# A change to a kernel

A Trainium2 kernel in raw Bass. Each change is traced through the code before it is run; then its result is given, and at the end why.

## The inputs

From the reference program:

~~~python
kernel_name = 'mk_xattn_seq_d1_seqx_r2_da25b8'
~~~

The reference program's inputs, by name, type and shape:

~~~text
x: float32 [4, 2048, 512]
ctx_1024: float32 [4, 77, 512]
mask_BxSxS2_bk1: bool [4, 2048, 77]
L0_xattn_wq: float32 [512, 512]
L0_xattn_wk: float32 [512, 512]
L0_xattn_wv: float32 [512, 512]
L0_xattn_wo: float32 [512, 512]
L0_xattn_gamma: float32 [512]
L0_xattn_beta: float32 [512]
~~~

## The kernel

This version passes the check below.

~~~python
import numpy as np
import concourse.bass as bass
from concourse import mybir
from contextlib import ExitStack
P = 128
NB, LQ, D, H, HD, LK = 4, 2048, 512, 16, 32, 77
KT = D // P
T = NB * LQ // P
NBLK = T // 4
TB = LQ // P
GW = 4 * LK
NG = 4
HH = H // 2
KM = 64
KR = 16
VC = (0, P, 3 * LK, NB * LK)
SCALE = float(np.float32(1.0) / np.sqrt(np.float32(HD)))
EPS = 1e-5
MASKED = -3.0e38
XR = 2
NX = 3
YS = 2
STEPS = [(t, 4) for t in range(0, T - 4, 4)] + [(T - 4, 2), (T - 2, 2)]
STEP_OF = {t + r: e for e, (t, n) in enumerate(STEPS) for r in range(n)}
E = len(STEPS)
PARTS = [(1, 0), (1, 1), (0, 0), (0, 1)]
VALUES = {t: STEP_OF[t - 5] for t in range(5, T - 4, 4)}
LAG = 6
LAST = T - 8
VFIN = T - 6
def slot(o):
    return o % 2 if o < LAST else 2 + o - LAST
def consts(o):
    return 3 * o if o < VFIN else 3 * VFIN + 2 * (o - VFIN)
def cross_attention_layernorm(nc, x, xT, ctxT, mask, wq, wk, wv, wo, gamma, beta, out):
    f32, f32r, u8 = mybir.dt.float32, mybir.dt.float32r, mybir.dt.uint8
    ALU = mybir.AluOpType
    ACT = mybir.ActivationFunctionType
    AX = mybir.AxisListType
    x_v = x.rearrange("(t p) d -> t p d", p=P)
    out_v = out.rearrange("(t p) d -> t p d", p=P)
    def w_v(w):
        return w.rearrange("(k p) n -> p k n", p=P)
    ctx = ExitStack()
    with ctx:
        def sb(name, shape, dt=f32):
            return ctx.enter_context(nc.sbuf_tensor(name, shape, dt))
        def sem(name):
            return ctx.enter_context(nc.semaphore(name))
        wqh = sb("wqh", [P, KT, D], f32r)
        wql = sb("wql", [P, KT, D], f32r)
        woh = sb("woh", [P, KT, D], f32r)
        wol = sb("wol", [P, KT, D], f32r)
        kh = sb("kh", [P, NG, NB, GW], f32r)
        kl = sb("kl", [P, NG, NB, GW], f32r)
        vm = sb("vm", [P, NB, 4, 2, HD])
        vr = sb("vr", [P, NB, 2, 2, HD])
        msk = sb("msk", [P, 2, TB, LK], u8)
        poison = sb("poison", [P, T])
        pf = sb("pf", [P, 2, TB])
        gam = sb("gam", [P, D])
        bet = sb("bet", [P, D])
        ident = sb("ident", [P, P])
        mhalf = sb("mhalf", [P, 1])
        xraw = sb("xraw", [P, NX, D])
        xh = sb("xh", [P, 2, KT, D], f32r)
        xl = sb("xl", [P, 2, KT, D], f32r)
        pr = sb("pr", [P, H, LK])
        pn = sb("pn", [P, 2, 5, P])
        nm = sb("nm", [P, 2, H])
        sm = sb("sm", [P, 2, H])
        rec = sb("rec", [P, 2, H])
        ptr = sb("ptr", [P, 2, 5, D])
        xres = sb("xres", [P, XR, D])
        st = sb("st", [P, 2 + T - LAST, 6])
        mv = sb("mv", [P, 2 + T - LAST, 2])
        rs = sb("rs", [P, 2 + T - LAST, 3])
        ql0 = sb("ql0", [P, NG, D], f32r)
        ql1 = sb("ql1", [P, NG, D], f32r)
        wv_sb = sb("wv_sb", [P, KT, D])
        with ExitStack() as start:
            def early(name, shape):
                return start.enter_context(nc.sbuf_tensor(name, shape, f32))
            wk_sb = early("wk_sb", [P, KT, D])
            wq_raw = early("wq_raw", [P, KT, D])
            wo_raw = early("wo_raw", [P, KT, D])
            ctx_sb = early("ctx_sb", [P, KT, D])[:, :, 0:NB * LK]
            vs = early("vs", [P, 3, 4, 2, 2, HD])
        qh0 = sb("qh0", [P, NG, D], f32r)
        qh1 = sb("qh1", [P, NG, D], f32r)
        ah = sb("ah", [P, NG, D], f32r)
        al = sb("al", [P, NG, D], f32r)
        z = sb("z", [P, 2, D])
        y = sb("y", [P, YS, D])
        qh, ql = (qh0, qh1), (ql0, ql1)
        def x_of(n):
            return (xraw[:, n] if n < NX else ptr[:, 0, 4, :] if n < KT else wo_raw[:, n - KT, :] if n < 2 * KT
                    else xraw[:, (n - 2 * KT) % NX])
        def x_arrived(n):
            return (d_x[n], 16) if n < 2 * KT else (d_xt[(n - 2 * KT) % NX], 16 * ((n - 2 * KT) // NX + 1))
        def z_of(o):
            return z[:, o % 2] if o < VFIN else wv_sb[:, o - VFIN] if o < VFIN + KT else xraw[:, o - VFIN - KT]
        def y_of(o):
            return y[:, o % YS] if o < LAST else z_of(o)
        bank = [ctx.enter_context(nc.psum_tensor(f"bank{i}", [P, 512], f32)) for i in range(8)]
        SB, PTB, AVB, MB = bank[0:2], bank[2:4], bank[4:6], bank[6:8]
        d_k = [sem(f"d_k{k}") for k in range(KT)]
        d_wq = [sem(f"d_wq{k}") for k in range(KT)]
        d_wv, d_wo = (sem(n) for n in ("d_wv", "d_wo"))
        d_vm = [sem(f"d_vm{i}") for i in range(2)]
        d_msk, d_gb = [sem(f"d_msk{i}") for i in range(2)], sem("d_gb")
        d_x = [sem(f"d_x{n}") for n in range(2 * KT)]
        d_xt = [sem(f"d_xt{i}") for i in range(NX)]
        d_xr = [sem(f"d_xr{i}") for i in range(XR)]
        d_y = [sem(f"d_y{i}") for i in range(YS)]
        d_end, d_xe = sem("d_end"), sem("d_xe")
        p_k, p_v, p_q, p_s, p_tp, p_pv, p_o = (
            sem(n) for n in ("p_k", "p_v", "p_q", "p_s", "p_tp", "p_pv", "p_o"))
        a_w, a_k, a_v, a_xh, a_qh, a_pt, a_exp, a_ah, a_ap = (
            sem(n) for n in ("a_w", "a_k", "a_v", "a_xh", "a_qh", "a_pt", "a_exp", "a_ah", "a_ap"))
        v_z, v_w, v_k, v_pf, v_ps, v_ql, v_st, v_max, v_sum, v_rec, v_al, v_res, v_bs, v_bn, v_y = (
            sem(n) for n in ("v_z", "v_w", "v_k", "v_pf", "v_ps", "v_ql", "v_st", "v_max", "v_sum", "v_rec",
                             "v_al", "v_res", "v_bs", "v_bn", "v_y"))
        g_z, g_vz, g_id, g_xl, g_wo, g_norm, g_c, g_ap, g_y = (
            sem(n) for n in ("g_z", "g_vz", "g_id", "g_xl", "g_wo", "g_norm", "g_c", "g_ap", "g_y"))
        misc = [("q", i) for i in range(2)]
        for t in range(T - 4):
            misc += [("o", t - LAG)] if t >= LAG else []
            misc += [("v", VALUES[t])] if t in VALUES else []
            misc += [("q", t + 4)]
        misc += [("o", T - 10), ("o", T - 9), ("v", E - 3), ("o", T - 8), ("o", T - 7), ("o", T - 6), ("v", E - 2), ("o", T - 5),
                 ("o", T - 4), ("v", E - 1), ("o", T - 3), ("o", T - 2), ("o", T - 1)]
        place = {use: n for n, use in enumerate(misc)}
        def misc_bank(use):
            return AVB[use[1] - 2] if use in (("q", 2), ("q", 3)) else MB[place[use] % 2]
        def misc_free(pe, use):
            n = place[use] - 2
            if n < 0:
                return
            kind, i = misc[n]
            if kind == "q":
                pe.wait_ge(v_ql, i + 1)
            elif kind == "o":
                pe.wait_ge(v_res, i + 1)
            else:
                pe.wait_ge(v_al, 4 * i + 2)
        def av_bank(e, part):
            return {(1, 0): PTB[1], (1, 1): misc_bank(("v", e)), (0, 0): AVB[0], (0, 1): AVB[1]}[part]
        def columns(e):
            t, n = STEPS[e]
            return slice((t % 4) * P, (t % 4 + n) * P)
        block = ctx.enter_context(nc.Block())
        @block.sync
        def _(sp):
            for k in range(KT):
                sp.dma_start(ctx_sb[:, k, :], ctxT[:, k, :]).then_inc(d_k[k], 16)
                sp.dma_start(wk_sb[:, k, :], w_v(wk)[:, k, :]).then_inc(d_k[k], 16)
            def load_slice(n):
                if n >= 2 * KT:
                    sp.wait_ge(g_xl, n - NX + 1 if n >= 2 * KT + NX else n - 2 * KT + 1)
                sp.dma_start(x_of(n), xT[n // KT, :, n % KT, :]).then_inc(x_arrived(n)[0], 16)
            def load_res(t):
                if t >= XR:
                    sp.wait_ge(v_res, t - XR + 1)
                sp.dma_start(xres[:, t % XR], x_v[t]).then_inc(d_xr[t % XR], 16)
            def load_mask(b):
                if b >= 2:
                    sp.wait_ge(v_st, NG * TB * (b - 1))
                    sp.wait_ge(v_ps, b - 1)
                sp.dma_start(msk[:, b % 2].rearrange("p t k -> p (t k)"),
                             mask[:, b * TB * LK:(b + 1) * TB * LK]).then_inc(d_msk[b % 2], 16)
            def place_v(b):
                for i in range(3):
                    lo, hi = max(0, VC[i] - b * LK), min(LK, VC[i + 1] - b * LK)
                    n, at = min(hi, KM) - lo, lo + b * LK - VC[i]
                    if n > 0:
                        for e in range(2):
                            sp.dma_start(vm[KM * e + lo:KM * e + lo + n, b].rearrange("p s h d -> p s (h d)"),
                                         vs[at:at + n, i, :, e].rearrange("p s h d -> p s (h d)")).then_inc(d_vm[b > 0], 16)
                    if lo < hi == LK:
                        for e in range(2):
                            for s in range(4):
                                row = KM * e + KR * s + KR
                                sp.dma_start(vr[row + KM - LK:row, b, :, s % 2, :],
                                             vs[at + KM - lo:at + LK - lo, i, s, e]).then_inc(d_vm[b > 0], 16)
            for k in range(KT):
                sp.dma_start(wq_raw[:, k, :], w_v(wq)[:, k, :]).then_inc(d_wq[k], 16)
                load_slice(k)
            sp.dma_start(wv_sb[:], w_v(wv)).then_inc(d_wv, 16)
            for n in range(4, 8):
                load_slice(n)
            load_mask(0)
            for n in range(8, 11):
                load_slice(n)
            sp.wait_ge(g_xl, 2 * KT)
            sp.dma_start(wo_raw[:], w_v(wo)).then_inc(d_wo, 16)
            load_mask(1)
            sp.dma_start(gam[:], gamma.partition_broadcast(P)).then_inc(d_gb, 16)
            sp.dma_start(bet[:], beta.partition_broadcast(P)).then_inc(d_gb, 16)
            for t in range(XR):
                load_res(t)
            for t in range(T + LAG):
                if t >= 1 and t + 10 < 4 * NBLK:
                    load_slice(t + 10)
                if t == 1:
                    sp.wait_ge(g_vz, 1)
                if 1 <= t <= 3:
                    sp.wait_ge(a_v, t)
                    for b in ((0,), (1, 2), (3,))[t - 1]:
                        place_v(b)
                if t in (TB + 1, 2 * TB + 1):
                    load_mask(t // TB + 1)
                o = t - LAG - 2
                if 0 <= o < LAST:
                    sp.wait_ge(g_y, o + 1)
                    sp.dma_start(out_v[o], y_of(o)).then_inc(d_y[o % YS], 16)
                if 0 <= t - LAG < VFIN - XR:
                    load_res(t - LAG + XR)
                if t == T - 8:
                    sp.wait_ge(g_xl, 4 * NBLK)
                    for o in range(VFIN, T):
                        sp.dma_start(z_of(o), x_v[o]).then_inc(d_xe, 16)
            for o in range(LAST, T):
                if o < VFIN:
                    sp.wait_ge(g_y, o + 1)
                else:
                    sp.wait_ge(v_y, 2 * (o - VFIN + 1))
                sp.dma_start(out_v[o], y_of(o)).then_inc(d_end, 16)
            for i in range(YS):
                sp.wait_ge(d_y[i], 16 * len(range(i, LAST, YS)))
            sp.wait_ge(d_end, 16 * (T - LAST))
        @block.tensor
        def _(pe):
            for k in range(KT):
                pe.wait_ge(d_k[k], 32)
                for g in range(NG):
                    mm = nc.tensor.matmul(bank[g][:, 0:NB * LK], wk_sb[:, k, g * P:(g + 1) * P], ctx_sb[:, k, :],
                                          start=(k == 0), stop=(k == KT - 1))
                    if k == KT - 1:
                        mm.then_inc(p_k, 1)
            def project_v(i):
                if i == 0:
                    pe.wait_ge(d_wv, 16)
                if i < 2:
                    pe.wait_ge(v_ql, i + 3)
                else:
                    pe.wait_ge(a_v, 1)
                for k in range(KT):
                    last = nc.tensor.matmul(AVB[i % 2][0:VC[i + 1] - VC[i], :], ctx_sb[:, k, VC[i]:VC[i + 1]], wv_sb[:, k, :],
                                            start=(k == 0), stop=(k == KT - 1))
                last.then_inc(p_v, 1)
            def project_q_slice(i, k):
                blk, m = i // 4, i % 4
                for n, (w, s) in enumerate(((wqh, xh), (wqh, xl), (wql, xh))):
                    last = nc.tensor.matmul(misc_bank(("q", i))[:], w[:, k, m * P:(m + 1) * P], s[:, blk % 2, k, :],
                                            start=(k == 0 and n == 0), stop=(k == KT - 1 and n == 2))
                if k == KT - 1:
                    last.then_inc(p_q, 1)
            def project_q(i):
                if i >= 4:
                    misc_free(pe, ("q", i))
                    pe.wait_ge(g_xl, 4 * (i // 4 + 1))
                for k in range(KT):
                    project_q_slice(i, k)
            def scores(t, groups):
                blk, r = t // 4, t % 4
                for g in groups:
                    i = NG * t + g
                    if t == 0:
                        pe.wait_ge(v_k, 4 * g + 4)
                    pe.wait_ge(v_ql, 4 * blk + g + 1)
                    if i >= 2:
                        pe.wait_ge(v_st, i - 1)
                    o = SB[i % 2][:, 0:GW]
                    for n, (w, s) in enumerate(((qh, kh), (qh, kl), (ql, kh))):
                        last = nc.tensor.matmul(o, w[blk % 2][:, g, r * P:(r + 1) * P], s[:, g, t // TB, :],
                                                start=(n == 0), stop=(n == 2))
                    last.then_inc(p_s, 1)
            def transpose_p(t, half, after=None):
                n = 2 * t + half
                pe.wait_ge(g_norm, n + 1)
                if n >= 1:
                    pe.wait_ge(a_pt, n)
                for s in range(4):
                    last = nc.tensor.transpose(PTB[0][:, s * P:(s + 1) * P], pn[:, half, s, :], ident[:])
                last.then_inc(p_tp, 1)
                if after is not None:
                    pe.wait_ge(v_al, 4 * after + 1)
                nc.tensor.transpose(PTB[1][:, 0:P], pn[:, half, 4, :], ident[:]).then_inc(p_tp, 1)
            def weigh_v(e):
                t, n = STEPS[e]
                b, cols = t // TB, columns(e)
                misc_free(pe, ("v", e))
                if e == 0:
                    pe.wait_ge(d_vm[0], 10 * 16)
                    pe.wait_ge(a_v, 3)
                else:
                    pe.wait_ge(v_al, 4 * e)
                for half in range(2):
                    pe.wait_ge(a_pt, 2 * (t + n - 1) + half + 1)
                    for s in range(4):
                        j = (s + 2 * half) % 4
                        for gi in range(2):
                            rows = slice(KM * gi, KM * gi + KM)
                            nc.tensor.matmul(av_bank(e, (half, gi))[HD * j:HD * (j + 1), 0:n * P], vm[rows, b, s, half, :],
                                             ptr[rows, half, s, cols], start=True, stop=False)
                for half, gi in PARTS:
                    for a in range(2):
                        rows, j = slice(KM * gi + HD * a, KM * gi + HD * (a + 1)), (a + half) % 2
                        mm = nc.tensor.matmul(av_bank(e, (half, gi))[2 * HD * j:2 * HD * (j + 1), 0:n * P],
                                              vr[rows, b, half, :, :].rearrange("p s d -> p (s d)"),
                                              ptr[rows, half, 4, cols], start=False, stop=True)
                    mm.then_inc(p_pv, 1)
            def project_o(t):
                r = t % 4
                misc_free(pe, ("o", t))
                o = misc_bank(("o", t))
                n = 0
                if t == 0:
                    pe.wait_ge(g_wo, 2 * KT)
                    pe.wait_ge(d_vm[1], 32 * 16)
                for i, (half, gi) in enumerate(PARTS):
                    k = 2 * half + gi
                    pe.wait_ge(v_al, 4 * STEP_OF[t] + i + 1)
                    for w, s in ((ah, woh), (ah, wol), (al, woh)):
                        last = nc.tensor.matmul(o[:], w[:, k, r * P:(r + 1) * P], s[:, k, :],
                                                start=(n == 0), stop=(n == 3 * KT - 1))
                        n += 1
                last.then_inc(p_o, 1)
            for k in range(KT):
                pe.wait_ge(v_w, k + 1)
                pe.wait_ge(g_xl, k + 1)
                project_q_slice(0, k)
                project_q_slice(1, k)
            project_q(2)
            project_q(3)
            for t in range(T - 4):
                scores(t, (0, 1))
                if t == 0:
                    project_v(0)
                if t == 1:
                    pe.wait_ge(g_id, 2)
                if t >= LAG:
                    project_o(t - LAG)
                if t in VALUES:
                    weigh_v(VALUES[t])
                    scores(t, (2, 3))
                    if t < LAG:
                        project_q(t + 4)
                    transpose_p(t - 1, 0, after=VALUES[t])
                else:
                    if t >= 1:
                        transpose_p(t - 1, 0)
                    scores(t, (2, 3))
                if 1 <= t < 3:
                    project_v(t)
                if t >= LAG or t not in VALUES:
                    project_q(t + 4)
                if t >= 1:
                    transpose_p(t - 1, 1)
            scores(T - 4, (0, 1))
            project_o(T - 10)
            transpose_p(T - 5, 0)
            scores(T - 4, (2, 3))
            project_o(T - 9)
            transpose_p(T - 5, 1)
            scores(T - 3, (0, 1))
            weigh_v(E - 3)
            scores(T - 3, (2, 3))
            transpose_p(T - 4, 0, after=E - 3)
            project_o(T - 8)
            transpose_p(T - 4, 1)
            scores(T - 2, (0, 1))
            project_o(T - 7)
            transpose_p(T - 3, 0)
            scores(T - 2, (2, 3))
            project_o(T - 6)
            transpose_p(T - 3, 1)
            scores(T - 1, (0, 1))
            weigh_v(E - 2)
            project_o(T - 5)
            scores(T - 1, (2, 3))
            transpose_p(T - 2, 0, after=E - 2)
            transpose_p(T - 2, 1)
            project_o(T - 4)
            transpose_p(T - 1, 0)
            transpose_p(T - 1, 1)
            weigh_v(E - 1)
            project_o(T - 3)
            project_o(T - 2)
            project_o(T - 1)
        @block.scalar
        def _(act):
            def keep(dst, src):
                return nc.scalar.activation(dst, src, ACT.Copy)
            def keep_x(n):
                act.wait_ge(*x_arrived(n))
                if n // KT >= 2:
                    act.wait_ge(p_q, 4 * (n // KT - 1))
                keep(xh[:, n // KT % 2, n % KT, :], x_of(n)).then_inc(a_xh, 1)
            def keep_q(i):
                blk, m = i // 4, i % 4
                act.wait_ge(p_q, i + 1)
                if i == 4:
                    act.wait_ge(v_w, KT)
                if blk >= 2:
                    act.wait_ge(p_s, 4 * NG * (blk - 1))
                keep(qh[blk % 2][:, m, :], misc_bank(("q", i))[:]).then_inc(a_qh, 1)
            def keep_pt(t, half):
                n = 2 * t + half
                cols = slice((t % 4) * P, (t % 4 + 1) * P)
                act.wait_ge(p_tp, 2 * n + 1)
                if t >= 4:
                    act.wait_ge(p_pv, 4 * STEP_OF[t // 4 * 4 - 4] + 4)
                keep(ptr[:, half, 0:4, cols], PTB[0][:].rearrange("p (c q) -> p c q", c=4))
                act.wait_ge(p_tp, 2 * n + 2)
                keep(ptr[:, half, 4, cols], PTB[1][:, 0:P]).then_inc(a_pt, 1)
            def exps(t, half):
                act.wait_ge(v_max, 2 * t + half + 1)
                for h in range(HH * half, HH * half + HH):
                    s = pr[:, h, :]
                    last = nc.scalar.activation(s, s, ACT.Exp, bias=nm[:, t % 2, h:h + 1], scale=1.0)
                last.then_inc(a_exp, 1)
            def keep_a(e):
                t, n = STEPS[e]
                if e == 0:
                    act.wait_ge(g_wo, 2 * KT)
                for i, part in enumerate(PARTS):
                    act.wait_ge(p_pv, 4 * e + i + 1)
                    if t >= 4:
                        act.wait_ge(p_o, t + n - 4)
                    keep(ah[:, 2 * part[0] + part[1], columns(e)], av_bank(e, part)[:, 0:n * P]).then_inc(a_ah, 1)
            def standardise(o):
                e = slot(o)
                act.wait_ge(g_c, consts(o) + 3)
                if YS <= o < LAST:
                    act.wait_ge(d_y[o % YS], 16 * (o // YS))
                nc.scalar.activation(y_of(o), z_of(o), ACT.Identity, bias=rs[:, e, 2:3],
                                     scale=rs[:, e, 1:2]).then_inc(a_ap, 1)
            def keep_k(g):
                act.wait_ge(p_k, g + 1)
                for j in range(4):
                    rows = slice(32 * j, 32 * j + 32)
                    nc.scalar.activation(kh[rows, g, :, j * LK:(j + 1) * LK],
                                         bank[g][rows, 0:NB * LK].rearrange("p (b k) -> p b k", b=NB), ACT.Copy,
                                         scale=SCALE).then_inc(a_k, 1)
            def keep_v(i):
                n = VC[i + 1] - VC[i]
                act.wait_ge(p_v, i + 1)
                keep(vs[0:n, i].rearrange("p s e h d -> p (s e h d)"), AVB[i % 2][0:n, :]).then_inc(a_v, 1)
            for k in range(KT):
                act.wait_ge(d_wq[k], 16)
                keep(wqh[:, k, :], wq_raw[:, k, :]).then_inc(a_w, 1)
                keep_x(k)
            act.wait_ge(v_z, 1)
            keep_k(0)
            keep_k(1)
            keep_q(0)
            keep_q(1)
            keep_k(2)
            keep_x(4)
            keep_q(2)
            keep_k(3)
            keep_x(5)
            keep_q(3)
            for n in range(6, 8):
                keep_x(n)
            for t in range(T - 4):
                if t >= 1:
                    keep_q(t + 3)
                if t >= 2:
                    keep_pt(t - 2, 1)
                if 1 <= t and t + 8 < 4 * NBLK:
                    keep_x(t + 8)
                if t > LAG:
                    standardise(t - LAG - 1)
                exps(t, 0)
                if t == 0:
                    keep_x(8)
                if t < 3:
                    keep_v(t)
                if t in VALUES:
                    keep_a(VALUES[t])
                if t >= 1:
                    keep_pt(t - 1, 0)
                exps(t, 1)
            keep_q(T - 1)
            keep_pt(T - 6, 1)
            standardise(T - 11)
            exps(T - 4, 0)
            keep_pt(T - 5, 0)
            exps(T - 4, 1)
            keep_pt(T - 5, 1)
            standardise(T - 10)
            exps(T - 3, 0)
            keep_a(E - 3)
            keep_pt(T - 4, 0)
            exps(T - 3, 1)
            standardise(T - 9)
            keep_pt(T - 4, 1)
            exps(T - 2, 0)
            keep_pt(T - 3, 0)
            exps(T - 2, 1)
            standardise(T - 8)
            keep_pt(T - 3, 1)
            exps(T - 1, 0)
            keep_a(E - 2)
            keep_pt(T - 2, 0)
            exps(T - 1, 1)
            standardise(T - 7)
            keep_pt(T - 2, 1)
            keep_pt(T - 1, 0)
            keep_pt(T - 1, 1)
            keep_a(E - 1)
        @block.vector
        def _(dve):
            nc.vector.memset(kh[:].bitcast(f32), 0.0).then_inc(v_z, 1)
            def low_k(g):
                for j in range(4):
                    rows = slice(32 * j, 32 * j + 32)
                    dve.wait_ge(a_k, 4 * g + j + 1)
                    nc.vector.scalar_tensor_tensor(
                        out=kl[rows, g, :, j * LK:(j + 1) * LK],
                        in0=bank[g][rows, 0:NB * LK].rearrange("p (b k) -> p b k", b=NB), scalar=SCALE,
                        in1=kh[rows, g, :, j * LK:(j + 1) * LK].bitcast(f32), op0=ALU.mult,
                        op1=ALU.subtract).then_inc(v_k, 1)
            def mask_all(b):
                ts = slice(b * TB, (b + 1) * TB)
                nc.vector.tensor_reduce(pf[:, 0], msk[:, b % 2], AX.X, ALU.min).then_inc(v_pf, 1)
                dve.wait_ge(v_pf, 2 * b + 1)
                nc.vector.tensor_scalar(pf[:, 1], pf[:, 0], MASKED, 10.0, ALU.mult, ALU.mult).then_inc(v_pf, 1)
                dve.wait_ge(v_pf, 2 * b + 2)
                nc.vector.tensor_tensor(poison[:, ts], pf[:, 1], pf[:, 1], ALU.subtract).then_inc(v_ps, 1)
            def low_q(i):
                blk, m = i // 4, i % 4
                dve.wait_ge(a_qh, i + 1)
                nc.vector.tensor_tensor(ql[blk % 2][:, m, :], misc_bank(("q", i))[:],
                                        qh[blk % 2][:, m, :].bitcast(f32), ALU.subtract).then_inc(v_ql, 1)
            def mask_max(t, half):
                b = t // TB
                if half == 0:
                    dve.wait_ge(d_msk[b % 2], 16 * (b // 2 + 1))
                if t >= 1:
                    dve.wait_ge(g_norm, 2 * (t - 1) + half + 1)
                for g in (2 * half, 2 * half + 1):
                    i = NG * t + g
                    dve.wait_ge(p_s, i + 1)
                    nc.vector.scalar_tensor_tensor(
                        out=pr[:, 4 * g:4 * g + 4, :],
                        in0=msk[:, b % 2, t % TB, :].unsqueeze(1).broadcast_to([P, 4, LK]), scalar=MASKED,
                        in1=SB[i % 2][:, 0:GW].rearrange("p (h k) -> p h k", h=4),
                        op0=ALU.mult, op1=ALU.add).then_inc(v_st, 1)
                dve.wait_ge(v_st, NG * t + 2 * half + 2)
                nc.vector.tensor_reduce(nm[:, t % 2, HH * half:HH * half + HH], pr[:, HH * half:HH * half + HH, :],
                                        AX.X, ALU.max, negate=True).then_inc(v_max, 1)
            def row_sums(t, half):
                hs = slice(HH * half, HH * half + HH)
                n = 2 * t + half + 1
                dve.wait_ge(a_exp, n)
                nc.vector.tensor_reduce(sm[:, t % 2, hs], pr[:, hs, :], AX.X, ALU.add).then_inc(v_sum, 1)
                dve.wait_ge(v_sum, n)
                nc.vector.reciprocal(rec[:, t % 2, hs], sm[:, t % 2, hs]).then_inc(v_rec, 1)
            def low_a(e, parts):
                n, cols = STEPS[e][1], columns(e)
                for i in parts:
                    g = 2 * PARTS[i][0] + PARTS[i][1]
                    dve.wait_ge(a_ah, 4 * e + i + 1)
                    nc.vector.tensor_tensor(al[:, g, cols], av_bank(e, PARTS[i])[:, 0:n * P],
                                            ah[:, g, cols].bitcast(f32), ALU.subtract).then_inc(v_al, 1)
            def residual(o):
                e = slot(o)
                dve.wait_ge(p_o, o + 1)
                if o < VFIN:
                    dve.wait_ge(d_xr[o % XR], 16 * (o // XR + 1))
                else:
                    dve.wait_ge(d_xe, 16 * (T - VFIN))
                if 2 <= o < VFIN:
                    dve.wait_ge(a_ap, o - 1)
                nc.vector.tensor_tensor(z_of(o), misc_bank(("o", o))[:], xres[:, o % XR, :] if o < VFIN else z_of(o),
                                        ALU.add).then_inc(v_res, 1)
                dve.wait_ge(v_res, o + 1)
                nc.vector.bn_stats(st[:, e], z_of(o)).then_inc(v_bs, 1)
                dve.wait_ge(v_bs, o + 1)
                nc.vector.bn_aggr(mv[:, e], st[:, e]).then_inc(v_bn, 1)
            def finish_1(o):
                dve.wait_ge(v_bn, o + 1)
                nc.vector.scalar_tensor_tensor(out=y_of(o), in0=z_of(o), scalar=mv[:, slot(o), 0:1], in1=gam[:],
                                               op0=ALU.subtract, op1=ALU.mult).then_inc(v_y, 1)
            def finish_2(o):
                dve.wait_ge(v_y, 2 * (o - VFIN) + 1)
                dve.wait_ge(g_c, consts(o) + 2)
                nc.vector.scalar_tensor_tensor(out=y_of(o), in0=y_of(o), scalar=rs[:, slot(o), 1:2], in1=bet[:],
                                               op0=ALU.mult, op1=ALU.add).then_inc(v_y, 1)
            for k in range(KT):
                dve.wait_ge(a_w, k + 1)
                nc.vector.tensor_tensor(wql[:, k, :], wq_raw[:, k, :], wqh[:, k, :].bitcast(f32),
                                        ALU.subtract).then_inc(v_w, 1)
            dve.wait_ge(g_z, 1)
            low_k(0)
            low_k(1)
            low_q(0)
            low_q(1)
            low_k(2)
            low_q(2)
            low_k(3)
            low_q(3)
            for t in range(T - 4):
                if t >= 1:
                    row_sums(t - 1, 1)
                if t in VALUES:
                    low_q(t + 3)
                mask_max(t, 0)
                if t >= 1 and t not in VALUES:
                    low_q(t + 3)
                if t in VALUES:
                    if t >= LAG:
                        residual(t - LAG)
                    low_a(VALUES[t], (0, 1))
                mask_max(t, 1)
                row_sums(t, 0)
                if t in VALUES:
                    low_a(VALUES[t], (2, 3))
                elif t >= LAG:
                    residual(t - LAG)
                if t % TB == 2:
                    mask_all(t // TB)
            row_sums(T - 5, 1)
            mask_max(T - 4, 0)
            low_q(T - 1)
            mask_max(T - 4, 1)
            row_sums(T - 4, 0)
            residual(T - 10)
            row_sums(T - 4, 1)
            mask_max(T - 3, 0)
            residual(T - 9)
            low_a(E - 3, (0, 1))
            mask_max(T - 3, 1)
            row_sums(T - 3, 0)
            low_a(E - 3, (2, 3))
            row_sums(T - 3, 1)
            mask_max(T - 2, 0)
            residual(T - 8)
            mask_max(T - 2, 1)
            row_sums(T - 2, 0)
            residual(T - 7)
            row_sums(T - 2, 1)
            mask_max(T - 1, 0)
            residual(T - 6)
            low_a(E - 2, (0, 1, 2, 3))
            mask_max(T - 1, 1)
            row_sums(T - 1, 0)
            residual(T - 5)
            finish_1(T - 6)
            row_sums(T - 1, 1)
            finish_2(T - 6)
            finish_1(T - 5)
            residual(T - 4)
            finish_2(T - 5)
            finish_1(T - 4)
            low_a(E - 1, (0, 1, 2, 3))
            finish_2(T - 4)
            residual(T - 3)
            finish_1(T - 3)
            residual(T - 2)
            finish_2(T - 3)
            finish_1(T - 2)
            residual(T - 1)
            finish_2(T - 2)
            finish_1(T - 1)
            finish_2(T - 1)
        @block.gpsimd
        def _(pool):
            nc.gpsimd.memset(kl[:].bitcast(f32), 0.0).then_inc(g_z, 1)
            nc.gpsimd.memset(mhalf[:], -0.5)
            nc.gpsimd.memset(ident[:], 0.0).then_inc(g_id, 1)
            pool.wait_ge(g_id, 1)
            nc.gpsimd.affine_select(out=ident[:], in_=ident[:], compare_op=ALU.not_equal, fill=1.0, base=0,
                                    pattern=[[-1, P]], channel_multiplier=1).then_inc(g_id, 1)
            nc.gpsimd.memset(vr[:], 0.0).then_inc(g_vz, 1)
            def low_x(n):
                pool.wait_ge(a_xh, n + 1)
                if n // KT >= 2:
                    pool.wait_ge(p_q, 4 * (n // KT - 1))
                nc.gpsimd.tensor_tensor(xl[:, n // KT % 2, n % KT, :], x_of(n),
                                        xh[:, n // KT % 2, n % KT, :].bitcast(f32), ALU.subtract).then_inc(g_xl, 1)
            def split_wo(k):
                pool.wait_ge(d_wo, 16)
                nc.gpsimd.tensor_copy(woh[:, k, :], wo_raw[:, k, :]).then_inc(g_wo, 1)
                pool.wait_ge(g_wo, 2 * k + 1)
                nc.gpsimd.tensor_tensor(wol[:, k, :], wo_raw[:, k, :], woh[:, k, :].bitcast(f32), ALU.subtract).then_inc(g_wo, 1)
            def normalise(t, half):
                hs = slice(HH * half, HH * half + HH)
                pool.wait_ge(v_rec, 2 * t + half + 1)
                if t >= 1:
                    pool.wait_ge(p_tp, 2 * (2 * (t - 1) + half) + 2)
                nc.gpsimd.tensor_tensor(pn[:, half, 0:4, :].rearrange("p s (e k) -> p (s e) k", e=2), pr[:, hs, 0:KM],
                                        rec[:, t % 2, hs].unsqueeze(2).broadcast_to([P, HH, KM]), ALU.mult)
                nc.gpsimd.tensor_tensor(pn[:, half, 4, :].rearrange("p (e s k) -> p s e k", e=2, s=4),
                                        pr[:, hs, LK - KR:LK].rearrange("p (s e) k -> p s e k", e=2),
                                        rec[:, t % 2, hs].rearrange("p (s e) -> p s e", e=2).unsqueeze(3)
                                        .broadcast_to([P, 4, 2, KR]), ALU.mult).then_inc(g_norm, 1)
            def deviation(o):
                e = slot(o)
                pool.wait_ge(v_ps, o // TB + 1)
                pool.wait_ge(v_bn, o + 1)
                if 2 <= o < LAST:
                    pool.wait_ge(a_ap, o - 1)
                nc.gpsimd.tensor_scalar(rs[:, e, 0:1], mv[:, e, 1:2], EPS, poison[:, o:o + 1], ALU.add,
                                        ALU.add).then_inc(g_c, 1)
                pool.wait_ge(g_c, consts(o) + 1)
                nc.gpsimd.tensor_tensor(rs[:, e, 1:2], rs[:, e, 0:1], mhalf[:], ALU.pow).then_inc(g_c, 1)
                if o < VFIN:
                    pool.wait_ge(g_c, consts(o) + 2)
                    nc.gpsimd.tensor_scalar(rs[:, e, 2:3], mv[:, e, 0:1], -1.0, rs[:, e, 1:2], ALU.mult,
                                            ALU.mult).then_inc(g_c, 1)
            def gain_and_shift(o):
                pool.wait_ge(a_ap, o + 1)
                nc.gpsimd.tensor_tensor(y_of(o), y_of(o), gam[:], ALU.mult).then_inc(g_ap, 1)
                pool.wait_ge(g_ap, o + 1)
                nc.gpsimd.tensor_tensor(y_of(o), y_of(o), bet[:], ALU.add).then_inc(g_y, 1)
            for n in range(8):
                low_x(n)
            for t in range(T - 4):
                if t > LAG:
                    deviation(t - LAG - 1)
                if t >= 1:
                    normalise(t - 1, 1)
                if t == LAG + 2:
                    pool.wait_ge(d_gb, 32)
                if t >= LAG + 2:
                    gain_and_shift(t - LAG - 2)
                if t + 8 < 4 * NBLK:
                    low_x(t + 8)
                normalise(t, 0)
                if 1 <= t <= KT:
                    split_wo(t - 1)
            deviation(T - 11)
            normalise(T - 5, 1)
            gain_and_shift(T - 12)
            normalise(T - 4, 0)
            deviation(T - 10)
            normalise(T - 4, 1)
            gain_and_shift(T - 11)
            deviation(T - 9)
            normalise(T - 3, 0)
            gain_and_shift(T - 10)
            normalise(T - 3, 1)
            deviation(T - 8)
            normalise(T - 2, 0)
            gain_and_shift(T - 9)
            normalise(T - 2, 1)
            deviation(T - 7)
            deviation(T - 6)
            normalise(T - 1, 0)
            deviation(T - 5)
            normalise(T - 1, 1)
            gain_and_shift(T - 8)
            deviation(T - 4)
            gain_and_shift(T - 7)
            deviation(T - 3)
            deviation(T - 2)
            deviation(T - 1)
def kernel(x, ctx_1024, mask_BxSxS2_bk1, L0_xattn_wq, L0_xattn_wk, L0_xattn_wv, L0_xattn_wo,
           L0_xattn_gamma, L0_xattn_beta):
    import concourse.bacc as bacc
    from concourse.bass_utils import run_bass_kernel_spmd
    nc = bacc.Bacc("TRN2", target_bir_lowering=False, num_devices=1, dynamic_dma_scratch_size=1024)
    c = np.ascontiguousarray
    x2 = np.asarray(x).reshape(NB * LQ, D)
    wo4 = np.asarray(L0_xattn_wo).reshape(2, 4, 2, HD, D).transpose(0, 2, 1, 3, 4)
    wo4 = np.stack([wo4[0], np.roll(wo4[1], 2, axis=1)])
    arrays = {
        "x": c(x2),
        "xT": c(x2.reshape(NBLK, 512, KT, P).transpose(0, 3, 2, 1)),
        "ctxT": c(np.asarray(ctx_1024).reshape(NB * LK, KT, P).transpose(2, 1, 0)),
        "mask": c(np.asarray(mask_BxSxS2_bk1).reshape(T, P, LK).transpose(1, 0, 2).reshape(P, T * LK)),
        "wq": c(L0_xattn_wq), "wk": c(L0_xattn_wk), "wv": c(np.asarray(L0_xattn_wv).reshape(D, 2, 4, 2, HD).transpose(0, 2, 3, 1, 4).reshape(D, D)), "wo": c(wo4.reshape(D, D)),
        "gamma": c(L0_xattn_gamma), "beta": c(L0_xattn_beta),
    }
    args = [nc.dram_tensor(n, a.shape, mybir.dt.from_np(a.dtype), kind="ExternalInput").ap() for n, a in arrays.items()]
    out = nc.dram_tensor("out", [NB * LQ, D], mybir.dt.float32, kind="ExternalOutput").ap()
    cross_attention_layernorm(nc, *args, out)
    r = run_bass_kernel_spmd(nc, [arrays], core_ids=[0])
    return r.results[0]["out"].reshape(NB, LQ, D)
~~~

## The check

Each version is built for the chip and then run in the instruction-level simulator with its race detector on. The run must end, and the outputs must be finite and agree with the reference within bounds. A version can fail by a data race, a semaphore race, a deadlock, NaN or inf, wrong values, a read of memory that it has not written, or a refusal by the build. The simulator fills memory that was never written with NaN and refuses most reads of bytes that still belong to an earlier tile. The race detector takes semaphore waits and drains, with what follows from them, as order. Queue order serves between TensorE's matmuls and transposes, except in the row-tile case below; on another engine it does not order a compute instruction's write after an earlier compute instruction's read, whatever the distance. It also counts as data races, when nothing orders them, two engines on one PSUM bank and 32-partition quadrant, reads included; two matmuls from different row tiles of one tiling mode into one bank and quadrant; and two Pool instructions in which different Q7 cores both read or both write the same 16 partitions, the cores being counted from each operand's start partition. A wait on an engine's compute instruction covers its earlier compute instructions. Most reads of SBUF or PSUM bytes last written under another tensor's name are refused, padding included.

## Change 1, to the kernel above

~~~diff
--- before.py
+++ after.py
@@ -9,6 +9,7 @@
 NBLK = T // 4
 TB = LQ // P
 GW = 4 * LK
+PW = 2 * LK
 NG = 4
 HH = H // 2
 KM = 64
@@ -52,7 +53,7 @@
         woh = sb("woh", [P, KT, D], f32r)
         wol = sb("wol", [P, KT, D], f32r)
         kh = sb("kh", [P, NG, NB, GW], f32r)
-        kl = sb("kl", [P, NG, NB, GW], f32r)
+        kd = sb("kd", [P, NG, 2, NB, PW], f32r)
         vm = sb("vm", [P, NB, 4, 2, HD])
         vr = sb("vr", [P, NB, 2, 2, HD])
         msk = sb("msk", [P, 2, TB, LK], u8)
@@ -63,43 +64,47 @@
         ident = sb("ident", [P, P])
         mhalf = sb("mhalf", [P, 1])
         xraw = sb("xraw", [P, NX, D])
-        xh = sb("xh", [P, 2, KT, D], f32r)
-        xl = sb("xl", [P, 2, KT, D], f32r)
+        with ExitStack() as split:
+            xh = split.enter_context(nc.sbuf_tensor("xh", [P, 2, KT, D], f32r))
+            xl = split.enter_context(nc.sbuf_tensor("xl", [P, 2, KT, D], f32r))
+        zt = sb("zt", [P, 4 * KT, D])
         pr = sb("pr", [P, H, LK])
         pn = sb("pn", [P, 2, 5, P])
         nm = sb("nm", [P, 2, H])
         sm = sb("sm", [P, 2, H])
         rec = sb("rec", [P, 2, H])
         ptr = sb("ptr", [P, 2, 5, D])
-        xres = sb("xres", [P, XR, D])
         st = sb("st", [P, 2 + T - LAST, 6])
         mv = sb("mv", [P, 2 + T - LAST, 2])
         rs = sb("rs", [P, 2 + T - LAST, 3])
         ql0 = sb("ql0", [P, NG, D], f32r)
         ql1 = sb("ql1", [P, NG, D], f32r)
-        wv_sb = sb("wv_sb", [P, KT, D])
         with ExitStack() as start:
             def early(name, shape):
                 return start.enter_context(nc.sbuf_tensor(name, shape, f32))
             wk_sb = early("wk_sb", [P, KT, D])
             wq_raw = early("wq_raw", [P, KT, D])
+            early("unused", [P, KT, D])
             wo_raw = early("wo_raw", [P, KT, D])
-            ctx_sb = early("ctx_sb", [P, KT, D])[:, :, 0:NB * LK]
+            wv_sb = early("wv_sb", [P, KT, D])
+            ctx_sb = early("ctx_sb", [P, KT, NB * LK])
             vs = early("vs", [P, 3, 4, 2, 2, HD])
-        qh0 = sb("qh0", [P, NG, D], f32r)
-        qh1 = sb("qh1", [P, NG, D], f32r)
+        qd = sb("qd", [P, NG, 2, D], f32r)
+        qn = sb("qn", [P, NG, D], f32r)
         ah = sb("ah", [P, NG, D], f32r)
         al = sb("al", [P, NG, D], f32r)
         z = sb("z", [P, 2, D])
         y = sb("y", [P, YS, D])
-        qh, ql = (qh0, qh1), (ql0, ql1)
+        xres = sb("xres", [P, XR, D])
+        ql = (ql0, ql1)
+        kt = ptr[:, 1].rearrange("p c q -> p (c q)")[:, 0:NG * NB * PW].rearrange("p (g b k) -> p g b k", g=NG, b=NB)
         def x_of(n):
             return (xraw[:, n] if n < NX else ptr[:, 0, 4, :] if n < KT else wo_raw[:, n - KT, :] if n < 2 * KT
                     else xraw[:, (n - 2 * KT) % NX])
         def x_arrived(n):
             return (d_x[n], 16) if n < 2 * KT else (d_xt[(n - 2 * KT) % NX], 16 * ((n - 2 * KT) // NX + 1))
         def z_of(o):
-            return z[:, o % 2] if o < VFIN else wv_sb[:, o - VFIN] if o < VFIN + KT else xraw[:, o - VFIN - KT]
+            return z[:, o % 2] if o < VFIN else zt[:, o - VFIN if o < VFIN + KT else o - VFIN + KT]
         def y_of(o):
             return y[:, o % YS] if o < LAST else z_of(o)
         bank = [ctx.enter_context(nc.psum_tensor(f"bank{i}", [P, 512], f32)) for i in range(8)]
@@ -113,6 +118,8 @@
         d_xt = [sem(f"d_xt{i}") for i in range(NX)]
         d_xr = [sem(f"d_xr{i}") for i in range(XR)]
         d_y = [sem(f"d_y{i}") for i in range(YS)]
+        d_kd = [sem(f"d_kd{g}") for g in range(NG)]
+        d_qd = [sem(f"d_qd{g}") for g in range(NG)]
         d_end, d_xe = sem("d_end"), sem("d_xe")
         p_k, p_v, p_q, p_s, p_tp, p_pv, p_o = (
             sem(n) for n in ("p_k", "p_v", "p_q", "p_s", "p_tp", "p_pv", "p_o"))
@@ -183,6 +190,22 @@
                                 row = KM * e + KR * s + KR
                                 sp.dma_start(vr[row + KM - LK:row, b, :, s % 2, :],
                                              vs[at + KM - lo:at + LK - lo, i, s, e]).then_inc(d_vm[b > 0], 16)
+            def pair_k(g):
+                sp.wait_ge(a_k, 4 * g + 4)
+                for u in range(2):
+                    sp.dma_start(kd[0:64, g, u].bitcast(f32), kh[64 * u:64 * u + 64, g, :, u * PW:(u + 1) * PW].bitcast(f32)
+                                 ).then_inc(d_kd[g], 16)
+                sp.wait_ge(v_k, 4 * g + 4)
+                sp.dma_start(kd[64:128, g, 0].bitcast(f32), kt[0:64, g]).then_inc(d_kd[g], 16)
+            def double_q(i):
+                blk, m = i // 4, i % 4
+                if blk >= 1:
+                    sp.wait_ge(p_s, NG * (4 * blk - 1) + m + 1)
+                sp.wait_ge(a_qh, i + 1)
+                for u in range(2):
+                    for v in range(2):
+                        sp.dma_start(qd[64 * v:64 * v + 64, m, u].bitcast(f32), qn[64 * u:64 * u + 64, m].bitcast(f32)
+                                     ).then_inc(d_qd[m], 16)
             for k in range(KT):
                 sp.dma_start(wq_raw[:, k, :], w_v(wq)[:, k, :]).then_inc(d_wq[k], 16)
                 load_slice(k)
@@ -190,6 +213,16 @@
             for n in range(4, 8):
                 load_slice(n)
             load_mask(0)
+            sp.wait_ge(v_z, 1)
+            sp.wait_ge(g_z, 1)
+            pair_k(0)
+            pair_k(1)
+            double_q(0)
+            double_q(1)
+            pair_k(2)
+            double_q(2)
+            pair_k(3)
+            double_q(3)
             for n in range(8, 11):
                 load_slice(n)
             sp.wait_ge(g_xl, 2 * KT)
@@ -197,9 +230,9 @@
             load_mask(1)
             sp.dma_start(gam[:], gamma.partition_broadcast(P)).then_inc(d_gb, 16)
             sp.dma_start(bet[:], beta.partition_broadcast(P)).then_inc(d_gb, 16)
-            for t in range(XR):
-                load_res(t)
             for t in range(T + LAG):
+                if 4 <= t <= T - 4 and t % 4 == 0:
+                    double_q(t + 3)
                 if t >= 1 and t + 10 < 4 * NBLK:
                     load_slice(t + 10)
                 if t == 1:
@@ -208,6 +241,10 @@
                     sp.wait_ge(a_v, t)
                     for b in ((0,), (1, 2), (3,))[t - 1]:
                         place_v(b)
+                if t == 5:
+                    sp.wait_ge(d_vm[1], 32 * 16)
+                    for o in range(XR):
+                        load_res(o)
                 if t in (TB + 1, 2 * TB + 1):
                     load_mask(t // TB + 1)
                 o = t - LAG - 2
@@ -216,8 +253,11 @@
                     sp.dma_start(out_v[o], y_of(o)).then_inc(d_y[o % YS], 16)
                 if 0 <= t - LAG < VFIN - XR:
                     load_res(t - LAG + XR)
+                if t % 4 == 3 and t < T - 4:
+                    for i in range(t + 1, t + 4):
+                        double_q(i)
                 if t == T - 8:
-                    sp.wait_ge(g_xl, 4 * NBLK)
+                    sp.wait_ge(p_q, T - 4)
                     for o in range(VFIN, T):
                         sp.dma_start(z_of(o), x_v[o]).then_inc(d_xe, 16)
             for o in range(LAST, T):
@@ -268,13 +308,18 @@
                     i = NG * t + g
                     if t == 0:
                         pe.wait_ge(v_k, 4 * g + 4)
+                        pe.wait_ge(d_kd[g], 48)
                     pe.wait_ge(v_ql, 4 * blk + g + 1)
                     if i >= 2:
                         pe.wait_ge(v_st, i - 1)
-                    o = SB[i % 2][:, 0:GW]
-                    for n, (w, s) in enumerate(((qh, kh), (qh, kl), (ql, kh))):
-                        last = nc.tensor.matmul(o, w[blk % 2][:, g, r * P:(r + 1) * P], s[:, g, t // TB, :],
-                                                start=(n == 0), stop=(n == 2))
+                    o = SB[i % 2]
+                    nc.tensor.matmul(o[:, 0:GW], ql[blk % 2][:, g, r * P:(r + 1) * P], kh[:, g, t // TB, :],
+                                     start=True, stop=False)
+                    if r == 0:
+                        pe.wait_ge(d_qd[g], 64 * (blk + 1))
+                    for u in range(2):
+                        last = nc.tensor.matmul(o[:, u * PW:(u + 1) * PW], qd[:, g, u, r * P:(r + 1) * P],
+                                                kd[:, g, u, t // TB, :], start=False, stop=(u == 1))
                     last.then_inc(p_s, 1)
             def transpose_p(t, half, after=None):
                 n = 2 * t + half
@@ -334,10 +379,11 @@
                 project_q_slice(1, k)
             project_q(2)
             project_q(3)
+            project_v(0)
             for t in range(T - 4):
                 scores(t, (0, 1))
                 if t == 0:
-                    project_v(0)
+                    project_v(1)
                 if t == 1:
                     pe.wait_ge(g_id, 2)
                 if t >= LAG:
@@ -352,8 +398,8 @@
                     if t >= 1:
                         transpose_p(t - 1, 0)
                     scores(t, (2, 3))
-                if 1 <= t < 3:
-                    project_v(t)
+                if t == 1:
+                    project_v(2)
                 if t >= LAG or t not in VALUES:
                     project_q(t + 4)
                 if t >= 1:
@@ -401,11 +447,12 @@
             def keep_q(i):
                 blk, m = i // 4, i % 4
                 act.wait_ge(p_q, i + 1)
-                if i == 4:
+                if i == 0:
                     act.wait_ge(v_w, KT)
-                if blk >= 2:
-                    act.wait_ge(p_s, 4 * NG * (blk - 1))
-                keep(qh[blk % 2][:, m, :], misc_bank(("q", i))[:]).then_inc(a_qh, 1)
+                if blk >= 1:
+                    act.wait_ge(d_qd[m], 64 * blk)
+                    act.wait_ge(v_ql, i - 3)
+                keep(qn[:, m, :], misc_bank(("q", i))[:]).then_inc(a_qh, 1)
             def keep_pt(t, half):
                 n = 2 * t + half
                 cols = slice((t % 4) * P, (t % 4 + 1) * P)
@@ -465,6 +512,7 @@
             keep_q(3)
             for n in range(6, 8):
                 keep_x(n)
+            keep_v(0)
             for t in range(T - 4):
                 if t >= 1:
                     keep_q(t + 3)
@@ -477,7 +525,7 @@
                 exps(t, 0)
                 if t == 0:
                     keep_x(8)
-                if t < 3:
+                if 1 <= t < 3:
                     keep_v(t)
                 if t in VALUES:
                     keep_a(VALUES[t])
@@ -520,7 +568,7 @@
                     rows = slice(32 * j, 32 * j + 32)
                     dve.wait_ge(a_k, 4 * g + j + 1)
                     nc.vector.scalar_tensor_tensor(
-                        out=kl[rows, g, :, j * LK:(j + 1) * LK],
+                        out=(kd[rows, g, 1] if j >= 2 else kt[rows, g].bitcast(f32r))[:, :, j % 2 * LK:(j % 2 + 1) * LK],
                         in0=bank[g][rows, 0:NB * LK].rearrange("p (b k) -> p b k", b=NB), scalar=SCALE,
                         in1=kh[rows, g, :, j * LK:(j + 1) * LK].bitcast(f32), op0=ALU.mult,
                         op1=ALU.subtract).then_inc(v_k, 1)
@@ -535,7 +583,7 @@
                 blk, m = i // 4, i % 4
                 dve.wait_ge(a_qh, i + 1)
                 nc.vector.tensor_tensor(ql[blk % 2][:, m, :], misc_bank(("q", i))[:],
-                                        qh[blk % 2][:, m, :].bitcast(f32), ALU.subtract).then_inc(v_ql, 1)
+                                        qn[:, m, :].bitcast(f32), ALU.subtract).then_inc(v_ql, 1)
             def mask_max(t, half):
                 b = t // TB
                 if half == 0:
@@ -595,7 +643,7 @@
                 dve.wait_ge(a_w, k + 1)
                 nc.vector.tensor_tensor(wql[:, k, :], wq_raw[:, k, :], wqh[:, k, :].bitcast(f32),
                                         ALU.subtract).then_inc(v_w, 1)
-            dve.wait_ge(g_z, 1)
+            dve.wait_ge(g_z, 2)
             low_k(0)
             low_k(1)
             low_q(0)
@@ -670,7 +718,8 @@
             finish_2(T - 1)
         @block.gpsimd
         def _(pool):
-            nc.gpsimd.memset(kl[:].bitcast(f32), 0.0).then_inc(g_z, 1)
+            nc.gpsimd.memset(kd[:].bitcast(f32), 0.0).then_inc(g_z, 1)
+            nc.gpsimd.memset(kt, 0.0).then_inc(g_z, 1)
             nc.gpsimd.memset(mhalf[:], -0.5)
             nc.gpsimd.memset(ident[:], 0.0).then_inc(g_id, 1)
             pool.wait_ge(g_id, 1)
~~~

### Trace

1. Diff by hunk.
- Constant `PW` = 154.
- `kl` goes; `kd` [P,4,2,4,154] f32r comes.
- `xh`, `xl` sit in the closed stack `split`; `zt` [P,16,512] follows.
- `xres` moves to the end; `wv_sb` moves into `start` with a filler `unused`; `ctx_sb` narrows to 308 columns.
- `qh0`, `qh1` become `qd` (16 KiB) and `qn` (8 KiB); `kt` is a view of `ptr[:, 1]`.
- `z_of` uses `zt`; semaphores `d_kd`, `d_qd` are new.
- SP gains `pair_k`, `double_q`, waits on `v_z`, `g_z`, late `load_res`, and `p_q` instead of `g_xl` at t = 56.
- `scores` becomes one ql matmul plus two half-width ones. `project_v` and `keep_v` move earlier.
- `keep_q` changes its target and waits, `low_k` its target and `low_q` its input; Pool memsets `kd` and `kt`, and DVE waits `g_z` 2.

2. Space. `kd` is 4·2·4·154·4 = 19712 bytes, the size of `kl`. `zt` is 32768, the size of `xh` plus `xl`. The early stack is 40960 + 4928 + 6144 = 52032. The late one is qd 16384, qn 8192, ah 8192, al 8192, z 4096, y 4096, xres 4096 = 53248. The old tail was 40960, with `wv_sb` 8192 and `xres` 4096 outside: also 53248. The whole stays at 225692 bytes before padding, against 229376 − 1024 = 228352. It fits as before.

3. Score arithmetic. `kd[0:64,g,u]` gets kh rows 64u..64u+63, columns of heads 2u, 2u+1. `kd[64:128,g,1]` gets the low part of j = 2, 3 from DVE in place; `kd[64:128,g,0]` gets `kt[0:64]`, the low part of j = 0, 1. Both halves of `qd[:,m,u]` hold qn rows 64u..64u+63. The product is qh·kh + qh·kl for the pair, and the first matmul adds ql·kh. Off-diagonal blocks come from the memsets of kh, kd and kt. The three terms are the old ones.

4. PSUM. `start=True` covers columns 0:308, so the bits are set for all of them; the u = 0 and u = 1 matmuls accumulate on 0:154 and 154:308. Is the missing stop on u = 0 harmful? The Trainium skill's PSUM page says `last_mm` has no observable effect, so the sum stands. Both matmuls are full-array with no row tiling, and `p_s` hangs on the last.

5. kd and kt hazards. SP waits `g_z` 1 (kd memset), `v_z` 1 (kh zeros), `a_k` 4g+4, then `v_k` 4g+4 before reading kt. DVE waits `g_z` 2, which covers both memsets. PE waits `d_kd[g]` 48 = 3·16 and `v_k`. `kt` takes 2464 of the 2560 elements of `ptr[:, 1]`; slice 3 of x uses `ptr[:, 0, 4]`, which is disjoint. The first overwrite is `keep_pt(0, 1)`, behind `p_tp`, and the transposes follow `scores(0, (0, 1))` and `scores(0, (2, 3))`, which together waited on every `d_kd`. Closed.

6. qd over old names. qd groups 0, 1 cover `wk_sb` and groups 2, 3 cover `wq_raw`. `double_q(0)` waits `a_qh` 1; ACT had waited `p_q` 1, later than the K matmuls on PE, and `v_w` 4 at i = 0; ACT's own reads of `wq_raw` precede. qn covers only `unused`. All of qd is written under its own name: u, v in {0,1}.

7. Reuse of q buffers. For i = 4, `double_q` waits `p_s` 4·3+0+1 = 13, the last read of qd group 0 in block 0. PE then waits `d_qd[0]` 128. `keep_q(4)` waits `d_qd[0]` 64 and `v_ql` 1, the two readers of qn slot 0. For i = 16: `d_qd[0]` 256, `v_ql` 13. Is `ql[blk % 2]` still guarded without the old `p_s` wait? `keep_q(8)` needs `d_qd[0]` 128, hence `double_q(4)`, hence `p_s` 13, the end of block 0's reads of ql0 group 0; `low_q` follows `a_qh`. Closed. Increments of a later block come only after waits for the earlier full count, so no partial count meets a wait.

8. Startup progress. SP has issued wq, wv and slices 0 to 7 before its new waits. ACT's keep_k, keep_q, `keep_x(7)` need nothing later from SP. `project_v(0)` waits `d_wv` and `v_ql` 3; DVE reaches `low_q(2)` without PE past `project_q(3)`. `project_v(1)` waits `v_ql` 4, and `project_v(2)` waits `a_v` 1; `keep_v` is in the same order.

9. SP loop. At t = 3, `double_q(6)` needs `scores(3, 2)` and `keep_q(6)`, both of trip 3. At t = 4, `double_q(7)` needs `keep_q(7)`, first in ACT trip 4, on PE's `project_q(7)` of trip 3. At t = 11 SP also waits `g_y` 4 (`gain_and_shift(3)`, Pool trip 11) and `v_res` 6 (`residual(5)`, DVE trip 11) before `double_q(12)`; neither needs PE trip 12. At t = 59 `load_res(55)` waits `v_res` 54, `residual(53)` of trip 59. Then 60, 61, 62 are doubled, and 63 at t = 60 after `keep_q(63)`. No cycle appears.

10. Late overlays. `al` covers `wv_sb`, whose only reader is PE before weigh_v. z and y cover ctx and part of vs; residual and standardise follow `p_o`, and `project_o(0)` waited `d_vm[1]` 512, with `weigh_v(0)` having waited `d_vm[0]` 160. xres starts 3264 bytes into vs, inside i = 1; only batches 1 to 3 read i ≥ 1. Their DMAs number 12 + 10 + 10 = 32, so SP's wait for 512 closes it. Batch 0 reads only i = 0, below that byte.

11. zt. Indices 0..3 are xh half 0; 8, 9 are xl half 0. SP waits `p_q` 60, the end of block 14, last user of half 0, whose PE waits imply `g_xl` 60. Block 15 uses half 1, indices 4..7 and 12..15. Residuals wait `d_xe` 96 and read the bytes as zt. PE's `project_q(59)` is trip 55, before SP needs it.

12. Legality. DMAs of kd and qd are f32 on both sides, by a bitcast except for the source `kt`, so nothing casts; the Trainium skill's DMA page makes a float32r destination a cast, allowed only from GpSimd, and this avoids it. `low_k` keeps one PSUM and one SBUF input, with 32-row starts. Whether the build wants f32r producers for f32r matmul operands is not shown; kh's memset already writes as f32.

13. Weighing: no fault was found. The riskiest new access is DVE rewriting ql and ACT rewriting qn without the old `p_s` wait; `act.wait_ge(d_qd[m], 64 * blk)` closes it through `double_q`, together with `act.wait_ge(v_ql, i - 3)` for `low_q`'s read of qn. Residual doubt lies in the f32-typed DMAs feeding f32r operands. The forecast is a pass.

Verdict before the run: it passes the check (chance of passing: 82 in 100).

### Result

The version passed the check.

## Why change 1 passed

A near version failed with a data race:

~~~text
RaceCondition: Serialization hazard (Pool instruction with Q7 core 0 writing SBUF partitions 64-79 then Pool instruction with Q7 core 4 writing SBUF partitions 64-79): the earlier instruction is Pool instruction #5 and engine Pool is only synchronized with Pool instructions through #4 when the current instruction issues; two Q7 cores both reading, or both writing, the same 16 SBUF partitions at the same time can corrupt data and hang the Pool engine (seen on trn2 hardware). Make the Pool engine wait for the earlier instruction's completion before it issues the current one.
Earlier instruction:
[cut]
~~~

From that version to this one:

~~~diff
--- before.py
+++ after.py
@@ -719,6 +719,6 @@
         @block.gpsimd
         def _(pool):
-            nc.gpsimd.memset(kd[64:128].bitcast(f32), 0.0).then_inc(g_z, 1)
-            nc.gpsimd.memset(kt[0:64], 0.0).then_inc(g_z, 1)
+            nc.gpsimd.memset(kd[:].bitcast(f32), 0.0).then_inc(g_z, 1)
+            nc.gpsimd.memset(kt, 0.0).then_inc(g_z, 1)
             nc.gpsimd.memset(mhalf[:], -0.5)
             nc.gpsimd.memset(ident[:], 0.0).then_inc(g_id, 1)
~~~

Every Pool instruction in the printed kernel starts at partition 0, so each Q7 core keeps the same 16 partitions from one instruction to the next. The change puts two Pool memsets in place of the one of `kl`, and each is needed on only half of the partitions: DMAs fill all of `kd[0:64]`, and nothing reads `kt[64:128]`. The lines that keep this right are `nc.gpsimd.memset(kd[:].bitcast(f32), 0.0)` and `nc.gpsimd.memset(kt, 0.0)`, both on all 128 partitions.

The near version wrote `kd[64:128]`. Cores are counted from the operand's start partition, so core 0 wrote partitions 64-79. `kt[0:64]` does not reach those partitions. The next one, `nc.gpsimd.memset(mhalf[:], -0.5)`, starts at 0 and writes 64-79 with core 4, with no wait in between. That pair is likely, since the message names cores 0 and 4 and partitions 64-79 but its instruction listing is cut. The bytes differ; the hazard is two cores writing the same 16 partitions at once. The rule comes from the message and the stated check, and the message reports it seen on trn2. The Trainium skill's GPSIMD page adds that consecutive Pool instructions are no barrier between cores.

The other risk, reuse of `qn` and `ql`, is held by `act.wait_ge(d_qd[m], 64 * blk)`, `act.wait_ge(v_ql, i - 3)` and `sp.wait_ge(p_s, NG * (4 * blk - 1) + m + 1)`.

The trace in hindsight. The forecast was right. Steps 5 to 7 decided it: the waits on `g_z`, `v_z`, `a_k`, `v_k`, `d_kd`, `p_q`, `a_qh`, `v_w`, `p_s`, `p_tp`, `d_qd` and `v_ql` order the writes and reuse of kd, kt, qd, qn and ql. Step 10 closes the overlay of xres on vs: 49152 - 45888 = 3264, and 12 + 10 + 10 = 32 DMAs. The trace has a gap: step 12 checks DVE starts and DMA types, but no step checks the start partitions of the two new Pool memsets, the place where the near version broke. The pass settles the doubt of step 13 for this kernel: the build accepts its SBUF-to-SBUF DMAs typed f32 into tensors that f32r matmuls read.

To carry over. When a change adds or narrows a Pool instruction, compare its operands' start partitions with those of the neighbouring Pool instructions: a different start shifts the Q7 cores onto other partitions, and without a wait two cores can write the same 16 even where the bytes differ.
